# A change to a kernel

A Trainium2 kernel in raw Bass. Each change is traced through the code before it is run; then its result is given, and at the end why.

## The inputs

From the reference program:

~~~python
kernel_name = 'mk_decoder_preln_d1_seqx_r4_067e12'
~~~

The reference program's inputs, by name, type and shape:

~~~text
x: float32 [1, 2048, 256]
ctx_768: float32 [1, 1601, 192]
L0_attn_in_proj_w: float32 [1024, 256]
L0_attn_conv_w: float32 [512, 4]
L0_attn_conv_b: float32 [512]
L0_attn_x_proj_w: float32 [48, 512]
L0_attn_dt_proj_w: float32 [512, 16]
L0_attn_dt_proj_b: float32 [512]
L0_attn_A_log: float32 [512, 16]
L0_attn_D: float32 [512]
L0_attn_out_proj_w: float32 [256, 512]
L0_attn_norm_w: float32 [256]
L0_attn_ffn_w1: float32 [1024, 256]
L0_attn_ffn_b1: float32 [1024]
L0_attn_ffn_w2: float32 [256, 1024]
L0_attn_ffn_b2: float32 [256]
L0_attn_ffn_norm_w: float32 [256]
L0_xattn_Wq: float32 [256, 256]
L0_xattn_bq: float32 [256]
L0_xattn_Wk: float32 [192, 256]
L0_xattn_bk: float32 [256]
L0_xattn_Wv: float32 [192, 256]
L0_xattn_bv: float32 [256]
L0_xattn_Wo: float32 [256, 256]
L0_xattn_bo: float32 [256]
L0_ffn_norm_gamma: float32 [256]
L0_ffn_slot_norm_gamma: float32 [256]
L0_ffn_slot_embeds: float32 [8, 128, 256]
L0_ffn_w1: float32 [8, 256, 1024]
L0_ffn_b1: float32 [8, 1024]
L0_ffn_w2: float32 [8, 1024, 256]
L0_ffn_b2: float32 [8, 256]
~~~

## The kernel

This version passes the check below. Parts that the changes do not touch are left out, as marked.

~~~python
from contextlib import ExitStack
import concourse.bass as bass
from concourse import mybir
F32 = mybir.dt.float32
BF16 = mybir.dt.bfloat16
ALU = mybir.AluOpType
ACT = mybir.ActivationFunctionType
AX = mybir.AxisListType.X
P = 128
T = 2048
DM = 256
DK = DM // P
DI = 512
DB = DI // P
# ... lines 15 to 17 left out
FH = 1024
FB = FH // P
NH, HD = 16, 16
KV = 1601
KB = -(-KV // P)
# ... lines 23 to 26 left out
C = 512
NC = T // C
CT = C // P
TT = T // P
EARLY_LATE = [(0, TT - CT), (TT - CT, TT)]
# ... lines 32 to 45 left out
DP = DB // 2
# ... lines 47 to 53 left out
TERMS = [(0, 0), (0, 1), (1, 0), (1, 1), (0, 2), (2, 0)]
XR = len(TERMS) * HD
KCOLS = [(o, min(512, KV - o)) for o in range(0, KV, 512)]
KSENT = DK * len(TERMS)
# ... lines 58 to 66 stand in the diff
    return sum(len(m) for m in K_MARKS[:j]) + K_MARKS[j].index(what) + K_MARKS[j].count(what)
def q_count(c, what, k=DK - 1):
    marks = Q_MARKS[c]
    return sum(len(m) for m in Q_MARKS[:c]) + marks.index(what) + (k + 1 if marks.count(what) > 1 else 1)
CH = {}
_at = 0
for _n, _w in (("conv_w", DB * TAPS), ("conv_b", DB), ("dt_b", DB), ("a_log", DB * NS), ("skip", DB),
               ("ffn_b1", FB), ("bq", DK), ("bk", DK), ("moe_b1", NE * FB)):
# ... lines 75 to 77 left out
def decoder_layer(nc, x_d, ctx_d, win_d, xproj_d, dtw_d, wout_d, w1_d, w2_d, wq_d, wk_d, wv_d, wo_d,
                  chan_d, scales_d, rows_d, slots_d, mw1_d, mw2_d, mb2_d, out_d, bc_scratch, kx_d, qx_d, vx_d):
    with ExitStack() as ctx:
# ... lines 81 to 139 left out
        vx = a.take(KB, NH, 2 * HD)
# ... lines 141 to 158 left out
        gate = m.take(FB, C)
# ... lines 160 to 162 left out
        w2 = m.take(FB, DM)
# ... lines 164 to 198 left out
        kf = Stack(hsum_at).take(DK, 512)
        ksq = Stack(h1_at).take(DK, 512)
# ... lines 201 to 211 left out
        xat = [xat_loop, xat_loop, xat_tail, xat_tail]
        qf_loop = Stack(a0t_at).take(DK, C)
        qf = [qf_loop, qf_loop, Stack(zs_at).take(DK, C), Stack(zs_at + DB * C).take(DK, C)]
# ... lines 215 to 245 left out
        hid = e2.take(2, FB, P)
# ... lines 247 to 257 left out
        for n in range(NW):
            e4 = Stack(at_slots if n == 0 else at_lg + (n - 1) * (DK * FH + FB * DM))
            mw.append((e4.take(DK, FH), e4.take(FB, DM)))
        e5 = Stack(at_slots + NE * DM)
        junk4 = e5.take(NE, DM)
        S = {name: sem(name) for name in """
            x_first w_first w_mamba consts prep_act prep_dve mamba_done
st1 ve1 rs1 a0_ready a0t_ps a0t_ready z_ps u_ps u_raw z_ready hist_in conv_step u_ready
            xdbl_ps xdbl_ready bc_stored b_even b_odd c_even c_odd dt_ps head_ready sp_in sp_act sp_step delta_ready
            du_ready da_ready dbu_ready scan_done carry_done hc_ready pair_ready y_acc skip_done
            yz_ready op_ps hsum_ready ss1 ms1 rms1 h1_ready h1t_ps h1t_ready ff1_ps g_ready ff2_ps
            r_ready ss2 ms2 rms2 rn_ready x1_ready
            w_attn w_out w_ffn row_out k_ps k_act kr_ready kx_out kx_in v_ps vx_ready vx_out vx_init
            st2  ve3 rs3 xa_ready xat_ps q_act q_ps qr_ready qp_done qx_out qx_in
# ... lines 272 to 308 left out
        def _(sp):
# ... lines 310 to 325 left out
            def store_keys(j, n):
                o, w = KCOLS[j]
                sp.wait_ge(S["k_act"], k_count(j, "kp%d" % n))
                for r, (_, b) in enumerate(TERMS):
                    if b == n:
                        for k in range(DK):
                            sp.dma_start(kx_d[HD * r:HD * r + HD, HALF * k:HALF * k + HALF, o:o + w],
                                         kp[n][:, k, 0:w]).then_inc(S["kx_out"], 16)
            def store_values(v):
                b, nb = VPAIRS[v]
                if v and v % 2 == 0:
                    sp.wait_ge(S["vx_out"], 16 * v)
                sp.wait_ge(S["vx_ready"], v + 1)
                sp.dma_start(vx_d[:, b:b + nb, :], vst[v % VST][:, 0:nb].rearrange("p b h d -> p b (h d)")).then_inc(S["vx_out"], 16)
            def store_queries(c, n):
                for r, (b, _) in enumerate(TERMS):
                    if b == n:
                        for k in range(DK):
                            sp.dma_start(qx_d[c, HD * r:HD * r + HD, HALF * k:HALF * k + HALF, :],
                                         qp[c][n][:, k, :]).then_inc(S["qx_out"], 16)
            def load_queries(c):
                sp.wait_ge(S["qx_out"], 16 * KSENT * (c + 1))
                landed = S["qx_in"] if c else S["kx_in"]
                sp.dma_start(qx[0:XR, c], qx_d[c, 0:XR, :, :]).then_inc(landed, 16)
                sp.dma_start(qx[XR:XR + 1, c], qx_d[c, XR:XR + 1, :, :]).then_inc(landed, 16)
            def load_ffn():
                sp.wait_ge(S["vx_out"], 16 * len(VPAIRS))
                sp.wait_ge(S["kx_out"], 16 * KSENT * len(KCOLS))
                sp.wait_ge(S["row_out"], 16 * (NC + 1))
                sp.dma_start(wout, wout_d).then_inc(S["w_out"], 16)
# ... lines 356 to 393 stand in the diff
                c, n = q // NS, q % HP * BG
                sp.dma_start(flat(bg[:, q % 2]), bc_scratch[c:c + 1, n:n + BG, :].rearrange("o n t -> o (n t)").to_broadcast([P, BG * C])).then_inc(b_in[q % 2], 16)
            def load_c(q):
                if q >= 2:
# ... lines 398 to 405 left out
            for c in range(NC):
                sp.wait_ge(S["bc_stored"], c * 16 + 16)
                for i in range(NS):
                    load_b(c * NS + i)
                    if c or i:
                        load_c(c * NS + i - 1)
                    if i == 10 and c + 1 < NC:
                        store_bc(c + 1)
                    keys_and_values_out(c * NS + i)
# ... lines 415 to 420 stand in the diff
            load_queries(0)
            load_queries(1)
            sp.dma_start(wo, wo_d).then_inc(S["w_attn"], 16)
            sp.wait_ge(S["mamba_done"], ENGINES)
            sp.dma_start(se, slots_d).then_inc(S["w_slots"], 16)
            for c in range(2, NC):
                for n in range(3):
                    sp.wait_ge(S["qp_done"], 3 * (c - 2) + n + 1)
                    store_queries(c, n)
# ... lines 430 to 454 left out
        def _(pool):
# ... lines 456 to 492 left out
            def key_rest(j, n):
                pool.wait_ge(S["k_act"], k_count(j, "kp1" if n else "ksq"))
                w = KCOLS[j][1]
                pool.tensor_tensor(kf[:, :, 0:w], kf[:, :, 0:w], kp[n][:, :, 0:w], ALU.subtract).then_inc(S["kr_ready"], 1)
            def query_root(c):
                pool.wait_ge(S["ve3"], c + 1)
                rsqrt(rstd[:, c * CT:c * CT + CT], ve[:, c * CT:c * CT + CT], CT).then_inc(S["rs3"], 1)
            def query_rest(c, n):
                pool.wait_ge(S["q_act"], q_count(c, "qp1" if n else "qsq"))
                pool.tensor_tensor(flat(qf[c]), flat(qf[c]), flat(qp[c][n]), ALU.subtract).then_inc(S["qr_ready"], 1)
# ... lines 503 to 508 left out
            pool.memset(zero_row[0:NH, :], 0.0).then_inc(S["vx_init"], 1)
            layer_norm_root(0)
            for c in range(NC):
# ... lines 512 to 539 stand in the diff
            query_root(2)
            second_root(NC - 1)
            pool.wait_ge(S["rms2"], NC)
            pool.sem_inc(S["mamba_done"], 1)
            query_root(3)
# ... lines 545 to 557 left out
        def _(act):
# ... lines 559 to 583 left out
            def step_input(c, p):
                h = c * DP + p
                if h:
                    act.wait_ge(S["du_ready"], h)
                for x in range(DP):
                    d = DP * p + x
                    act.wait_ge(S["dt_ps"], h * DP + x + 1)
                    act.activation(sp_exp[:, x], work(x), ACT.Abs, bias=ch("dt_b")[:, d:d + 1]).then_inc(S["sp_act"], 1)
                    act.activation(delta[:, d], work(x), ACT.Relu, bias=ch("dt_b")[:, d:d + 1]).then_inc(S["sp_in"], 1)
# ... lines 593 to 600 left out
            def head_decays(c, p):
                h = c * DP + p
                act.wait_ge(S["delta_ready"], h + 1)
# ... lines 604 to 627 left out
            def first_squares(c):
                for i in range(CT):
                    act.wait_ge(S["hsum_ready"], c * 2 + i // 2 + 1)
# ... lines 631 to 635 left out
            def hidden(c, f0):
                for f in range(f0, f0 + 2):
                    act.wait_ge(S["ff1_ps"], c * FB + f + 1)
                    act.activation(gate[:, f], work(f), ACT.Gelu,
                                   bias=ch("ffn_b1")[:, f:f + 1]).then_inc(S["g_ready"], 1)
            def second_squares(c):
                for i in range(CT):
                    act.wait_ge(S["r_ready"], c * 2 + i // 2 + 1)
                    act.activation(junk[:, i], h1[:, i], ACT.Square, accum_out=sq3[:, i:i + 1]).then_inc(S["ss2"], 1)
# ... lines 645 to 651 stand in the diff
                for k in range(DK):
                    act.wait_ge(S["k_ps"], DK * j + k + 1)
                    if k and j == len(KCOLS) - 1:
                        act.wait_ge(S["v_ps"], len(VPAIRS))
                    act.activation(kf[:, k, 0:w], work(k)[:, 0:w], ACT.Identity, bias=ch("bk")[:, k:k + 1]).then_inc(S["k_act"], 1)
                act.wait_ge(S["k_act"], k_count(j, "kf"))
                act.activation(kp[0][:, :, 0:w], kf[:, :, 0:w], ACT.Copy).then_inc(S["k_act"], 1)
                act.activation(ksq[:, :, 0:w], kf[:, :, 0:w], ACT.Square).then_inc(S["k_act"], 1)
            def key_part(j, n):
                w = KCOLS[j][1]
                act.wait_ge(S["kr_ready"], 2 * j + n)
                act.activation(kp[n][:, :, 0:w], kf[:, :, 0:w], ACT.Copy).then_inc(S["k_act"], 1)
            def key_lengths(j):
                w = -(-KCOLS[j][1] // P) * NH
                act.wait_ge(S["kn_ps"], j + 1)
                act.activation(n_all[:, j * 4 * NH:j * 4 * NH + w], ps[:, 7, 0:w], ACT.Copy).then_inc(S["k_act"], 1)
            def values(v):
                b, nb = VPAIRS[v]
# ... lines 670 to 672 left out
                if v >= VST:
                    act.wait_ge(S["vx_out"], 32 * ((v - VST) // 2 + 1))
# ... lines 675 to 680 left out
            def turned_query(c):
                if c:
                    act.wait_ge(S["q_act"], q_count(c - 1, Q_MARKS[c - 1][-1]))
                for k in range(DK):
                    act.wait_ge(S["xat_ps"], c * DK + k + 1)
                    act.activation(xat[c][:, k], query_bank(c, 2, k), ACT.Copy).then_inc(S["q_act"], 1)
            def query_parts(c):
                if c < 2:
                    act.wait_ge(S["skip_done"], (NC - 1) * DP)
                    act.wait_ge(S["du_ready"], (NC - 1) * DP)
                if c == 1:
                    act.wait_ge(S["qx_out"], 16 * KSENT)
                for k in range(DK):
                    act.wait_ge(S["q_ps"], c * DK + k + 1)
                    act.activation(qf[c][:, k], query_bank(c, 4, k), ACT.Identity, bias=ch("bq")[:, k:k + 1]).then_inc(S["q_act"], 1)
                act.wait_ge(S["q_act"], q_count(c, "qf"))
                if c < 2:
                    act.activation(flat(qp[c][0]), flat(qf[c]), ACT.Copy).then_inc(S["q_act"], 1)
                act.activation(flat(xat[c]), flat(qf[c]), ACT.Square).then_inc(S["q_act"], 1)
            def query_part(c, n):
                act.wait_ge(S["qr_ready"], 2 * c + n)
                act.activation(flat(qp[c][n]), flat(qf[c]), ACT.Copy).then_inc(S["q_act"], 1)
            def query_lengths(c):
                act.wait_ge(S["qn_ps"], c + 1)
                at_col = NK + c * CT * NH
                act.activation(n_all[:, at_col:at_col + CT * NH], ps[:, 7 if c < 2 else 2, 0:CT * NH], ACT.Copy).then_inc(S["q_act"], 1)
# ... lines 707 to 715 left out
            step_input(0, 0)
# ... lines 717 to 719 left out
            decays(0)
            for c in range(NC):
                more = c + 1 < NC
# ... lines 723 to 743 stand in the diff
                            gate_input(c + 1, d)
                        for d in range(i - 14, i - 12):
# ... lines 746 to 752 stand in the diff
                    if i == 23 and more:
                        step_exp(c + 1, 0)
# ... lines 755 to 789 stand in the diff
            first_squares(NC - 1)
            turned_h1(NC - 1)
            for f in range(0, FB, 2):
                hidden(NC - 1, f)
            turned_query(2)
            second_squares(NC - 1)
            query_parts(2)
            query_lengths(2)
            act.wait_ge(S["ss2"], NC * CT)
            act.sem_inc(S["mamba_done"], 1)
            turned_query(3)
            query_parts(3)
            query_lengths(3)
# ... lines 803 to 855 left out
            for x in range(NE):
                if x >= 2:
                    act.wait_ge(S["eo_ps"], x - 1)
                for f in range(FB):
                    if f % 4 == 0:
                        act.wait_ge(S["h_ps"], 2 * x + f // 4 + 1)
                    act.activation(hid[:, x % 2, f], ps[:, 2 * (x % 2) + f // 4, tok(f % 4)], ACT.Gelu,
                                   bias=ch("moe_b1")[:, x * FB + f:x * FB + f + 1]).then_inc(S["hid_ready"], 1)
        @block.vector
        def _(dve):
# ... lines 866 to 924 left out
            def step_size(c, p):
                h = c * DP + p
                half = flat(delta[:, DP * p:DP * p + DP])
                dve.wait_ge(S["sp_in"], h * DP + DP)
                dve.wait_ge(S["sp_step"], h * 3 + 3)
                dve.tensor_tensor(half, half, flat(sp_cor), ALU.add).then_inc(S["delta_ready"], 1)
            def step_channels(c, p):
                h = c * DP + p
                dve.wait_ge(S["delta_ready"], h + 1)
# ... lines 934 to 963 left out
            def gated(c, p):
                h = c * DP + p
                dve.wait_ge(S["y_acc"], (h + 1) * HP)
                dve.wait_ge(S["z_ready"], c * DB + DP * (p + 1))
                half = flat(zs[:, c % 2, DP * p:DP * p + DP])
                dve.tensor_tensor(half, banks(0, DP), half, ALU.mult).then_inc(S["yz_ready"], 1)
            def first_residual(c, b):
                dve.wait_ge(S["op_ps"], c * 2 + b + 1)
                if c == 0 and b == 0:
                    dve.wait_ge(S["k_act"], k_count(len(KCOLS) - 1, "kp2"))
                dve.tensor_tensor(flat(hsum[:, 2 * b:2 * b + 2]), work(b), flat(a0[:, c % 3, 2 * b:2 * b + 2]),
                                  ALU.add).then_inc(S["hsum_ready"], 1)
# ... lines 976 to 991 left out
            def second_norm(c):
                dve.wait_ge(S["rms2"], c + 1)
                for i in range(CT):
                    dve.scalar_tensor_tensor(h1[:, i], h1[:, i], rstd3[:, i:i + 1], scales[:, 1, :],
                                             ALU.mult, ALU.mult).then_inc(S["rn_ready"], 1)
            def mamba_out(c):
                dve.wait_ge(S["rn_ready"], c * CT + CT)
                dve.tensor_tensor(xtile(c * CT, CT), xtile(c * CT, CT), h1, ALU.add).then_inc(S["x1_ready"], 1)
            def query_stats(c):
                dve.wait_ge(S["x1_ready"], c + 1)
                for t in range(c * CT, c * CT + CT):
                    dve.bn_stats(stat[:, t, :], xt[:, t, :]).then_inc(S["st2"], 1)
            def query_variance(c):
                t0, t1 = c * CT, c * CT + CT
                dve.wait_ge(S["st2"], 2 * t0 + CT)
                for t in range(t0, t1):
                    dve.bn_aggr(mv[:, t, :], stat[:, t, :]).then_inc(S["st2"], 1)
                dve.wait_ge(S["st2"], 2 * t1)
                dve.tensor_scalar(ve[:, t0:t1], mv[:, t0:t1, 1], 1e-5, None, ALU.add).then_inc(S["ve3"], 1)
            def normed_query(c):
                if c == 0:
                    dve.wait_ge(S["z_ready"], NC * DB)
                else:
                    dve.wait_ge(S["xat_ps"], c * DK)
                dve.wait_ge(S["rs3"], c + 1)
                for i in range(CT):
                    t = c * CT + i
                    dve.tensor_scalar(xa[c][:, i], xt[:, t, :], mv[:, t, 0:1], rstd[:, t:t + 1],
                                      ALU.subtract, ALU.mult).then_inc(S["xa_ready"], 1)
            def between(c, i):
                more = c + 1 < NC
                if c == 0:
                    if i == 1:
                        norm_stats(1)
                    if i == 2:
                        norm_moments(1)
# ... lines 1028 to 1061 stand in the diff
                        norm_stats(c + 2)
                    if i == 16:
                        norm_moments(c + 2)
# ... lines 1065 to 1081 stand in the diff
                    if i == 25:
                        step_rest(c + 1, 0)
                    if i == 26:
                        step_sum(c + 1, 0)
# ... lines 1086 to 1109 left out
            gated(NC - 1, 1)
            second_residual(NC - 2)
            second_mean(NC - 2)
            for b in range(2):
                first_residual(NC - 1, b)
            second_norm(NC - 2)
            mamba_out(NC - 2)
# ... lines 1117 to 1119 left out
            query_stats(2)
            query_variance(2)
            normed_query(2)
            dve.wait_ge(S["k_act"], k_count(len(KCOLS) - 1, "lengths"))
# ... lines 1124 to 1131 left out
            second_norm(NC - 1)
            mamba_out(NC - 1)
            dve.wait_ge(S["x1_ready"], NC)
            dve.sem_inc(S["mamba_done"], 1)
            query_stats(3)
            query_variance(3)
            normed_query(3)
            dve.wait_ge(S["q_act"], q_count(NC - 1, "lengths"))
# ... lines 1140 to 1156 left out
            for c in range(2, NC):
                dve.wait_ge(S["q_act"], q_count(c, "lengths"))
                for n in range(3):
                    dve.tensor_copy(flat(qp[c][n]), flat(qf[c])).then_inc(S["qp_done"], 1)
                    if n < 2:
                        dve.wait_ge(S["qp_done"], 3 * (c - 2) + n + 1)
                        dve.tensor_tensor(flat(qf[c]), flat(qf[c]), flat(qp[c][n]), ALU.subtract).then_inc(S["qr_ready"], 1)
# ... lines 1164 to 1234 left out
            early, late = EARLY_LATE
# ... lines 1236 to 1239 left out
            for t in range(*late):
                dve.bn_stats(stat[:, t, :], xt[:, t, :]).then_inc(S["st5"], 1)
            token_moments(*late)
# ... lines 1243 to 1246 left out
            token_mean_square(1, *late)
            normed_tokens(4, early[1])
            token_scale(1, *late)
            normed_tokens(*late)
# ... lines 1251 to 1285 left out
        def _(pe):
# ... lines 1287 to 1296 left out
            def key_lengths(j):
                o, w = KCOLS[j]
                pe.wait_ge(S["k_act"], k_count(j, "ksq"))
                for b in range(0, w, P):
                    n = min(P, w - b)
                    for k in range(DK):
                        at_col = b // P * NH + k * HALF
                        last = mm(ps[0:n, 7, at_col:at_col + HALF], ksq[:, k, b:b + n], sel[:, :], start=True, stop=True)
                last.then_inc(S["kn_ps"], 1)
            def values(v):
                b0, nb = VPAIRS[v]
# ... lines 1308 to 1314 left out
            def keys_and_values(i):
                if i == 1:
                    pe.wait_ge(S["sp_in"], DP)
                    keys(0)
                if i == 10:
                    pe.wait_ge(S["u_raw"], 2 * DB)
                    key_lengths(0)
# ... lines 1322 to 1331 stand in the diff
                if i == 23:
                    pe.wait_ge(S["sp_in"], DB + DP)
                    key_lengths(2)
                if 24 <= i < 30:
                    if i == 25:
                        pe.wait_ge(S["k_act"], k_count(2, "lengths"))
# ... lines 1338 to 1353 left out
            def project_query(c):
                if c == 0:
                    pe.wait_ge(S["w_out"], 16 * 2)
                for k in range(DK):
                    for x in range(DK):
                        if k == 0:
                            pe.wait_ge(S["q_act"], q_count(c, "xat", x))
                        last = mm(query_bank(c, 4, k), wq[:, x, tok(k)], xat[c][:, x], start=(x == 0), stop=(x == DK - 1))
                    last.then_inc(S["q_ps"], 1)
            def query_lengths(c):
                pe.wait_ge(S["q_act"], q_count(c, "qsq"))
                for i in range(CT):
                    for k in range(DK):
                        at_col = i * NH + k * HALF
# ... lines 1368 to 1387 stand in the diff
                    pe.wait_ge(S["sp_in"], (c - 1) * DB + DB)
                for k in range(DK):
                    for i in range(CT):
                        if k == 0:
# ... lines 1392 to 1404 left out
            def gates(c, d):
                if d < 2:
                    pe.wait_ge(S["u_raw"], c * DB + DP + d + 1)
                    if c == 1:
                        pe.wait_ge(S["k_act"], k_count(1, "kf"))
                    if c >= 2:
                        pe.wait_ge(S["hsum_ready"], (c - 2) * 2 + d + 1)
# ... lines 1412 to 1421 left out
            def step_input(c, p):
                if p == 0:
                    pe.wait_ge(S["xdbl_ready"], c + 1)
                    pe.wait_ge(S["z_ready"], c * DB + DB)
                    if c == 1:
                        pe.wait_ge(S["k_act"], k_count(2, "kf"))
                    if c >= 2:
                        pe.wait_ge(S["h1t_ready"], (c - 2) * DK + DK)
                else:
                    pe.wait_ge(S["sp_in"], c * DB + DP)
                    if c == 0:
                        pe.wait_ge(S["k_act"], k_count(0, "kf"))
                    if c == 1:
                        pe.wait_ge(S["vx_ready"], len(VPAIRS))
                        pe.wait_ge(S["k_act"], k_count(len(KCOLS) - 1, "lengths"))
# ... lines 1437 to 1446 left out
            def add_states(j):
                if j in SUMMED:
                    pe.wait_ge(S["pair_ready"], SUMMED.index(j) + 1)
# ... lines 1450 to 1453 left out
                        last = mm(bank(x), ident[:, :], state(2 * j + s)[:, x], start=False,
                                  stop=(j % HP == HP - 1 and (j in SUMMED or s == 1)))
                last.then_inc(S["y_acc"], 1)
            def out_project(c, i):
# ... lines 1458 to 1465 stand in the diff
                    if c + 1 < NC:
                        pe.wait_ge(S["sp_in"], (c + 1) * DB + DB)
                for d in range(DB):
                    last = mm(work(i // 2)[:, part(i % 2)], zs[:, c % 2, d, tok(i)], wout[:, d],
                              start=(d == 0), stop=(d == DB - 1))
                if i % 2:
                    last.then_inc(S["op_ps"], 1)
            def turn_h1(c):
# ... lines 1474 to 1480 stand in the diff
                            pe.wait_ge(S["h1_ready"], c * CT + i + 1)
                        last = turn(work(k)[:, tok(i)], h1[:, i, tok(k)])
                    last.then_inc(S["h1t_ps"], 1)
            def hidden(c, f):
                if f == 0:
                    if c == 0:
                        pe.wait_ge(S["w_ffn"], 16 * 2)
                    pe.wait_ge(S["h1t_ready"], c * DK + DK)
                    if c + 2 < NC:
# ... lines 1490 to 1495 stand in the diff
            def ffn_out(c, i, h):
                acc = work(i // 2)[:, part(i % 2)]
# ... lines 1498 to 1503 stand in the diff
                    if i % 2:
                        last.then_inc(S["ff2_ps"], 1)
            turn_input(0)
# ... lines 1507 to 1512 left out
            step_input(0, 0)
            pe.wait_ge(S["w_mamba"], 16 * 3)
            pe.wait_ge(S["prep_dve"], 2 + DB)
            pe.wait_ge(S["w_attn"], 16 * 3)
            for c in range(NC):
# ... lines 1518 to 1547 stand in the diff
                        hidden(c - 1, i - 23)
                        hidden(c - 1, i - 22)
                    if i in (30, 31) and c and more:
                        ffn_out(c - 1, i - 30, 0)
                        ffn_out(c - 1, i - 30, 1)
                    if c == 0:
                        keys_and_values(i)
                    if c == 1 and i == 1:
                        pe.wait_ge(S["vx_ready"], len(VPAIRS))
# ... lines 1557 to 1571 stand in the diff
            turn_h1(NC - 1)
            for f in range(FB):
                hidden(NC - 1, f)
            turn_query(2)
            for s in range(2 * CT):
                ffn_out(NC - 1, s // 2, s % 2)
# ... lines 1578 to 1580 left out
            query_lengths(2)
            pe.wait_ge(S["q_act"], q_count(2, "lengths"))
            turn_query(3)
            project_query(3)
            query_lengths(3)
# ... lines 1586 to 1595 left out
            pe.wait_ge(S["kx_in"], 16 * 5)
# ... lines 1597 to 1626 left out
            def attend(c, v, first):
# ... lines 1628 to 1634 left out
                for x in range(G):
                    last = mm(ps[2 * HD * x:2 * HD * x + 2 * HD, 6 + g % 2, :], vx[0:n, b, G * g + x, :],
# ... lines 1637 to 1747 left out
            for x in range(NE + 1):
                if x < NE:
                    pe.wait_ge(S["slt_ready"], x + 1)
                    pe.wait_ge(w_exp[x % NW], 32 * (x // NW + 1))
                    if x >= 2:
                        pe.wait_ge(S["hid_ready"], FB * (x - 1))
                    for f in range(FB):
# ... lines 1755 to 1759 left out
                if x >= 1:
# ... lines 1761 to 1764 left out
                    for f in range(FB):
                        pe.wait_ge(S["hid_ready"], FB * y + f + 1)
                        mm(acc, hid[:, y % 2, f], mw[y % NW][1][:, f], start=(f == 0), stop=False)
                    mm(acc, ones[0:1, :], b2[0:1, y, :], start=False, stop=True).then_inc(S["eo_ps"], 1)
            for t in range(TT):
                if t >= 8:
                    pe.wait_ge(S["res_ready"], t - 7)
                if t == 0:
                    pe.wait_ge(S["hid_ready"], FB * NE)
# ... lines 1774 to 1780 left out
def kernel(x, ctx_768, L0_attn_in_proj_w, L0_attn_conv_w, L0_attn_conv_b, L0_attn_x_proj_w, L0_attn_dt_proj_w,
# ... lines 1782 to 1797 left out
    ins = {
# ... lines 1799 to 1819 left out
        "mw2": np.asarray(L0_ffn_w2).reshape(NE, FB, P, DM).transpose(0, 2, 1, 3),
# ... lines 1821 to 1830 left out
    vx = nc.dram_tensor("vx_scratch", (P, KB, NH * 2 * HD), F32, kind="Internal").ap()
    decoder_layer(nc, *args, out, scratch, kx, qx, vx)
    r = run(nc, [arrays], core_ids=[0])
    return r.results[0]["out"].reshape(1, T, DM)
~~~

## The check

Each version is built for the chip and then run in the instruction-level simulator with its race detector on. The run must end, and the outputs must be finite and agree with the reference within bounds. A version can fail by a data race, a semaphore race, a deadlock, NaN or inf, wrong values, a read of memory that it has not written, or a refusal by the build. The simulator fills memory that was never written with NaN and refuses most reads of bytes that still belong to an earlier tile.

## Change 1, to the kernel above

~~~diff
--- before.py
+++ after.py
@@ -58,9 +58,9 @@
 NK = KB * NH
 VPAIRS = [(b, min(2, KB - b)) for b in range(0, KB, 2)]
 VST = 3
-K_MARKS = [["kf", "kf", "kp0", "ksq", "kp1", "kp2", "lengths"]] * 3 + [["kf", "kf", "kp0", "ksq", "kp1", "lengths", "kp2"]]
-Q_MARKS = [["xat", "xat", "qf", "qf", "qp0", "qsq", "qp1", "qp2", "lengths"],
-           ["xat", "xat", "qf", "qf", "qp0", "qsq", "qp1", "lengths", "qp2"],
+K_MARKS = [["kf", "kf", "kp0", "ksq", "kp1", "kp2", "lengths"]] * 2 + [["kf", "kf", "kp0", "ksq", "kp1", "lengths", "kp2"]] * 2
+Q_MARKS = [["xat", "xat", "qf", "qf", "qp0", "qsq", "lengths", "qp1", "qp2"],
+           ["xat", "xat", "qf", "qf", "qp0", "qsq", "lengths", "qp1", "qp2"],
            ["xat", "xat", "qf", "qf", "qsq", "lengths"],
            ["xat", "xat", "qf", "qf", "qsq", "lengths"]]
 def k_count(j, what):
@@ -356,38 +356,37 @@
                 for dst, src in ((w1, w1_d), (w2, w2_d)):
                     sp.dma_start(dst, src).then_inc(S["w_ffn"], 16)
             def keys_and_values_out(q):
-                if q in (4, 9, 12):
-                    store_keys((4, 9, 12).index(q), 0)
-                if q in (5, 9, 13):
-                    store_keys((5, 9, 13).index(q), 1)
-                if q in (6, 10, 14):
-                    store_keys((6, 10, 14).index(q), 2)
+                if q in (4, 9, 14):
+                    store_keys((4, 9, 14).index(q), 0)
+                if q in (5, 10, 15):
+                    store_keys((5, 10, 15).index(q), 1)
+                if q in (6, 11, 16):
+                    store_keys((6, 11, 16).index(q), 2)
                 if q in (14, 15, 16):
                     store_values(2 * q - 28)
                     store_values(2 * q - 27)
                 if q == 17:
                     store_values(6)
-                if q in (17, 18, 19):
-                    store_keys(3, q - 17)
+                if q == 18:
+                    store_keys(3, 0)
                 if q == 19:
+                    store_keys(3, 1)
+                if q == 20:
+                    store_keys(3, 2)
                     load_ffn()
             def queries_out(q):
                 if q == 0:
                     sp.wait_ge(S["hist_in"], NC)
                     sp.dma_start(wq, wq_d).then_inc(S["w_out"], 16)
-                if q in (6, 11):
-                    sp.wait_ge(S["q_act"], q_count(q // 11, "qp0"))
-                    store_queries(q // 11, 0)
-                if q in (7, 12):
-                    sp.wait_ge(S["q_act"], q_count(q // 12, "qp1"))
-                    store_queries(q // 12, 1)
                 if q in (8, 13):
-                    sp.wait_ge(S["q_act"], q_count(q // 13, "qp2"))
-                    store_queries(q // 13, 2)
-                if q == 14:
-                    sp.wait_ge(S["delta_ready"], NC * DP)
-                    sp.wait_ge(S["vx_out"], 16 * len(VPAIRS))
-                    sp.dma_start(vx.rearrange("p b h d -> p b (h d)"), vx_d).then_inc(S["kx_in"], 16)
+                    sp.wait_ge(S["q_act"], q_count(q // 13, "qp0"))
+                    store_queries(q // 13, 0)
+                if q in (10, 15):
+                    sp.wait_ge(S["q_act"], q_count(q // 15, "qp1"))
+                    store_queries(q // 15, 1)
+                if q == 11:
+                    sp.wait_ge(S["q_act"], q_count(0, "qp2"))
+                    store_queries(0, 2)
             def load_b(q):
                 if q >= 2:
                     sp.wait_ge(S["dbu_ready"], 2 * BG * (q - 1))
@@ -415,6 +414,11 @@
                     if c == NC - 1:
                         queries_out(i)
             load_c(NC * NS - 1)
+            sp.wait_ge(S["q_act"], q_count(1, "qp2"))
+            store_queries(1, 2)
+            sp.wait_ge(S["delta_ready"], NC * DP)
+            sp.wait_ge(S["vx_out"], 16 * len(VPAIRS))
+            sp.dma_start(vx.rearrange("p b h d -> p b (h d)"), vx_d).then_inc(S["kx_in"], 16)
             sp.wait_ge(S["y_acc"], NC * NP)
             sp.dma_start(kx[0:XR], kx_d[0:XR, :, :]).then_inc(S["kx_in"], 16)
             sp.dma_start(kx[XR:XR + 1], kx_d[XR:XR + 1, :, :]).then_inc(S["kx_in"], 16)
@@ -512,28 +516,28 @@
                 for i in range(NU):
                     w = c * NU + i
                     scan_input(w)
-                    if c == 0 and i in (3, 13, 21):
-                        key_rest((3, 13, 21).index(i), 0)
-                    if c == 0 and i in (6, 16, 23):
-                        key_rest((6, 16, 23).index(i), 1)
-                    if c == 1 and i in (0, 2):
-                        key_rest(3, i // 2)
+                    if c == 0 and i in (5, 15, 25):
+                        key_rest((5, 15, 25).index(i), 0)
+                    if c == 0 and i in (8, 18, 28):
+                        key_rest((8, 18, 28).index(i), 1)
+                    if c == 1 and i in (2, 5):
+                        key_rest(3, i // 5)
                     if c == NC - 1:
-                        if i in (2, 10):
-                            query_root(i // 10)
-                        if i in (9, 18):
-                            query_rest(i // 18, 0)
-                        if i in (11, 20):
-                            query_rest(i // 20, 1)
+                        if i in (4, 16):
+                            query_root(i // 16)
+                        if i in (15, 26):
+                            query_rest(i // 26, 0)
+                        if i in (18, 29):
+                            query_rest(i // 29, 1)
                     if w % 2 == 0 and w // 2 - 2 in SUMMED:
                         add_pair(w // 2 - 2)
-                    if i == 2 and c == 0:
+                    if i == 5 and c == 0:
                         layer_norm_root(1)
-                    if i == 5 and c >= 2:
+                    if i == (7 if c + 1 < NC else 9) and c >= 2:
                         second_root(c - 2)
-                    if i == 15 and c >= 1:
+                    if i == (17 if c + 1 < NC else 14) and c >= 1:
                         first_root(c - 1)
-                    if i == 18 and c + 2 < NC:
+                    if i == 19 and c + 2 < NC:
                         layer_norm_root(c + 2)
             second_root(NC - 2)
             first_root(NC - 1)
@@ -645,7 +649,7 @@
             def key_parts(j):
                 w = KCOLS[j][1]
                 if j:
-                    act.wait_ge(S["k_act"], k_count(j - 1, "lengths"))
+                    act.wait_ge(S["k_act"], k_count(j - 1, K_MARKS[j - 1][-1]))
                     act.wait_ge(S["kx_out"], 16 * KSENT * j)
                 else:
                     act.wait_ge(S["row_out"], 16 * (NC + 1))
@@ -723,21 +727,21 @@
                 for i in range(NU):
                     if c * NU + i + 1 < NW_ALL:
                         decays(c * NU + i + 1)
-                    if i == 3 and c >= 2:
+                    if i == (3 if more else 5) and c >= 2:
                         second_squares(c - 2)
-                    if i == 4:
+                    if i == (4 if more else 5):
                         step_input(c, 1)
-                    if i == 5:
+                    if i == (5 if more else 6):
                         step_exp(c, 1)
                         step_log(c, 1)
                     if i == 6 and more:
                         turned_input(c + 1)
-                    if i == 9:
+                    if i == (9 if more else 10):
                         head_decays(c, 1)
                     if i in (8, 10) and more:
                         conv_input(c + 1, i - 8)
                         conv_input(c + 1, i - 7)
-                    if i == 13 and c:
+                    if i == (13 if more else 10) and c:
                         first_squares(c - 1)
                     if i in (14, 16) and more:
                         for d in range(i - 14, i - 12):
@@ -746,7 +750,7 @@
                             channel(c + 1, d)
                     if i == 18 and more:
                         rank_b_c(c + 1)
-                    if i == 20 and c:
+                    if i == (20 if more else 16) and c:
                         turned_h1(c - 1)
                     if i == 22 and more:
                         step_input(c + 1, 0)
@@ -755,35 +759,35 @@
                         step_log(c + 1, 0)
                     if i in (24, 26, 28, 30) and c and more:
                         hidden(c - 1, i - 24)
-                    if i in (22, 24, 26, 28) and not more:
-                        hidden(c - 1, i - 22)
+                    if i in (17, 19, 21, 24) and not more:
+                        hidden(c - 1, 2 * (17, 19, 21, 24).index(i))
                     if c == 0:
-                        if i in (2, 12, 20, 31):
-                            key_parts((2, 12, 20, 31).index(i))
-                        if i in (5, 15, 22):
-                            key_part((5, 15, 22).index(i), 1)
-                        if i in (8, 17, 24):
-                            key_part((8, 17, 24).index(i), 2)
-                        if i in (11, 19, 24):
-                            key_lengths((11, 19, 24).index(i))
+                        if i in (2, 12, 21, 31):
+                            key_parts((2, 12, 21, 31).index(i))
+                        if i in (5, 15, 25):
+                            key_part((5, 15, 25).index(i), 1)
+                        if i in (8, 18, 28):
+                            key_part((8, 18, 28).index(i), 2)
+                        if i in (11, 18, 25):
+                            key_lengths((11, 18, 25).index(i))
                         if i >= 25:
                             values(i - 25)
                     if c == 1:
-                        if i in (1, 3):
-                            key_part(3, i // 2 + 1)
+                        if i in (2, 5):
+                            key_part(3, i // 5 + 1)
                         if i == 2:
                             key_lengths(3)
                     if c == NC - 1:
-                        if i in (6, 15):
-                            turned_query(i // 15)
-                        if i in (8, 17):
-                            query_parts(i // 17)
-                        if i in (10, 19):
-                            query_part(i // 19, 1)
-                        if i in (14, 19):
-                            query_lengths(i // 19)
-                        if i in (12, 21):
-                            query_part(i // 21, 2)
+                        if i in (11, 20):
+                            turned_query(i // 20)
+                        if i in (12, 23):
+                            query_parts(i // 23)
+                        if i in (14, 25):
+                            query_lengths(i // 25)
+                        if i in (15, 26):
+                            query_part(i // 26, 1)
+                        if i in (18, 29):
+                            query_part(i // 29, 2)
                     if i == 28 and more:
                         head_decays(c + 1, 0)
             second_squares(NC - 2)
@@ -1028,34 +1032,35 @@
                         norm_variance(1)
                     if i == 4:
                         normed_input(1)
-                if i == 2 and c >= 2:
+                late = 0 if more else 1
+                if i == 2 and c:
+                    gated(c - 1, 1)
+                if i == 2 + 2 * late and c >= 2:
                     second_residual(c - 2)
-                if i == 3 and c:
-                    gated(c - 1, 1)
-                if i == 4 and c >= 2:
+                if i == 4 + 2 * late and c >= 2:
                     second_mean(c - 2)
-                if i == 6:
+                if i == 6 + late:
                     step_rounded(c, 1)
-                    if c >= 2:
-                        second_norm(c - 2)
-                if i == 7:
+                if i == 6 + 2 * late and c >= 2:
+                    second_norm(c - 2)
+                if i == 7 + late:
                     step_rest(c, 1)
-                    if c >= 2:
-                        mamba_out(c - 2)
-                if i == 8:
+                if i == 7 + 2 * late and c >= 2:
+                    mamba_out(c - 2)
+                if i == 8 + late:
                     step_sum(c, 1)
                     step_size(c, 1)
-                if i == 9:
+                if i == 9 + late:
                     step_channels(c, 1)
-                if i == 10:
+                if i == 10 + late:
                     step_heads(c, 1)
                 if i in (9, 10, 11, 12) and more:
                     convolution(c + 1, i - 9)
                 if i == 13 and more:
                     conv_keep(c + 1)
-                if i in (12, 13) and c:
-                    first_residual(c - 1, i - 12)
-                if i == 14 and c:
+                if i in (12 - 4 * late, 13 - 4 * late) and c:
+                    first_residual(c - 1, i - 12 + 4 * late)
+                if i == 14 - 3 * late and c:
                     first_mean(c - 1)
                 if c + 2 < NC:
                     if i == 15:
@@ -1065,17 +1070,17 @@
                         norm_variance(c + 2)
                     if i == 20:
                         normed_input(c + 2)
-                if i == 17 and c:
+                if i == 17 - 3 * late and c:
                     first_norm(c - 1)
-                if i == 19:
+                if i == 18:
                     gated(c, 0)
                 if c == NC - 1:
-                    if i in (0, 8):
-                        query_stats(i // 8)
-                    if i in (1, 9):
-                        query_variance(i // 9)
-                    if i in (4, 12):
-                        normed_query(i // 12)
+                    if i in (0, 12):
+                        query_stats(i // 12)
+                    if i in (1, 13):
+                        query_variance(i // 13)
+                    if i in (5, 16):
+                        normed_query(i // 16)
                 if more:
                     if i == 24:
                         step_rounded(c + 1, 0)
@@ -1322,10 +1327,10 @@
                 if i == 11:
                     pe.wait_ge(S["k_act"], k_count(0, "lengths"))
                     keys(1)
-                if i == 18:
+                if i == 17:
                     pe.wait_ge(S["z_ready"], 2 * DB)
                     key_lengths(1)
-                if i == 19:
+                if i == 18:
                     pe.wait_ge(S["xdbl_ready"], 2)
                     pe.wait_ge(S["k_act"], k_count(1, "lengths"))
                     keys(2)
@@ -1368,20 +1373,21 @@
                         last = mm(ps[:, 7 if c < 2 else 2, at_col:at_col + HALF], xat[c][:, k, tok(i)], sel[:, :], start=True, stop=True)
                 last.then_inc(S["qn_ps"], 1)
             def queries(i):
-                if i == 5:
-                    pe.wait_ge(S["sp_in"], NC * DB)
+                if i == 10:
+                    pe.wait_ge(S["hsum_ready"], 2 * (NC - 1))
                     turn_query(0)
-                if i == 7:
+                if i == 11:
                     project_query(0)
                 if i == 13:
-                    pe.wait_ge(S["hsum_ready"], 2 * (NC - 1))
                     query_lengths(0)
-                if i == 14:
-                    pe.wait_ge(S["q_act"], q_count(0, "lengths"))
+                if i == 19:
+                    pe.wait_ge(S["g_ready"], (NC - 2) * FB + 4)
                     turn_query(1)
-                if i == 16:
+                if i == 22:
+                    pe.wait_ge(S["g_ready"], (NC - 2) * FB + 6)
                     project_query(1)
-                if i == 18:
+                if i == 24:
+                    pe.wait_ge(S["g_ready"], (NC - 2) * FB + 8)
                     query_lengths(1)
             def turn_input(c):
                 if c:
@@ -1458,8 +1464,6 @@
                 if i == 0:
                     if c == 0:
                         pe.wait_ge(S["w_out"], 16)
-                    if c == NC - 2:
-                        pe.wait_ge(S["q_act"], q_count(0, "qf"))
                     pe.wait_ge(S["yz_ready"], c * DP + DP)
                     if c + 2 < NC:
                         pe.wait_ge(S["u_raw"], (c + 2) * DB + DB)
@@ -1474,7 +1478,7 @@
                 if c + 2 < NC:
                     pe.wait_ge(S["xdbl_ready"], c + 3)
                 elif c == NC - 2:
-                    pe.wait_ge(S["q_act"], q_count(1, "lengths"))
+                    pe.wait_ge(S["q_act"], q_count(0, "lengths"))
                 for k in range(DK):
                     for i in range(CT):
                         if k == 0:
@@ -1490,6 +1494,8 @@
                         pe.wait_ge(S["sp_in"], (c + 2) * DB + DP)
                 if f >= 2:
                     pe.wait_ge(S["g_ready"], c * FB + f - 1)
+                if c == NC - 2 and f in (4, 6):
+                    pe.wait_ge(S["q_act"], q_count(1, "xat" if f == 4 else "qf"))
                 for k in range(DK):
                     last = mm(work(f), w1[:, k, tok(f)], h1t[:, k], start=(k == 0), stop=(k == DK - 1))
                 last.then_inc(S["ff1_ps"], 1)
@@ -1498,6 +1504,8 @@
                 for f in range(h * FB // 2, (h + 1) * FB // 2):
                     if i == 0 and f == 0:
                         pe.wait_ge(S["g_ready"], c * FB + FB)
+                    if i == 2 and f == 0 and c == NC - 2:
+                        pe.wait_ge(S["q_act"], q_count(1, "lengths"))
                     mm(acc, gate[:, f, tok(i)], w2[:, f], start=(f == 0), stop=False)
                 if h:
                     last = mm(acc, ones[0:1, :], rows[0:1, 0, :], start=False, stop=True)
@@ -1518,30 +1526,35 @@
                 more = c + 1 < NC
                 for i in range(NU):
                     w = c * NU + i
-                    if i < 2 and c >= 2:
-                        ffn_out(c - 2, 2 + i, 0)
-                        ffn_out(c - 2, 2 + i, 1)
+                    if i == 3 and more:
+                        step_input(c, 1)
+                    if i == (19 if more else 15) and c:
+                        turn_h1(c - 1)
                     if i in (3, 19):
                         skip(c, i // 16)
                     if w >= 3 and w % 2:
                         add_states((w - 3) // 2)
-                    if i == 3:
+                    if i < 2 and c >= 2:
+                        ffn_out(c - 2, 2 + i, 0)
+                        ffn_out(c - 2, 2 + i, 1)
+                    if i == 4 and not more:
                         step_input(c, 1)
                     if i == 5 and more:
                         turn_input(c + 1)
                     if i in (7, 9) and more:
                         channels(c + 1, i - 7)
                         channels(c + 1, i - 6)
-                    if i in (10, 11) and c:
+                    if i in (10, 11) and c and more:
                         out_project(c - 1, 2 * i - 20)
                         out_project(c - 1, 2 * i - 19)
+                    if i in (6, 7) and not more:
+                        out_project(c - 1, 2 * i - 12)
+                        out_project(c - 1, 2 * i - 11)
                     if i in (13, 15) and more:
                         gates(c + 1, i - 13)
                         gates(c + 1, i - 12)
                     if i == 17 and more:
                         rank_b_c(c + 1)
-                    if i == 19 and c:
-                        turn_h1(c - 1)
                     if i == 21 and more:
                         step_input(c + 1, 0)
                     if i in (23, 25, 27, 29) and c and more:
@@ -1557,15 +1570,15 @@
                         key_lengths(3)
                     if not more:
                         queries(i)
-                        if i in (21, 23, 25, 27):
-                            hidden(c - 1, i - 21)
-                            hidden(c - 1, i - 20)
-                        if i >= 29:
-                            ffn_out(c - 1, i - 29, 0)
-                            ffn_out(c - 1, i - 29, 1)
+                        if i in (16, 18, 20, 23):
+                            f = 2 * (16, 18, 20, 23).index(i)
+                            hidden(c - 1, f)
+                            hidden(c - 1, f + 1)
+                        if i in (25, 26, 28, 29):
+                            s = (25, 26, 28, 29).index(i)
+                            ffn_out(c - 1, s, 0)
+                            ffn_out(c - 1, s, 1)
             add_states(NC * NP - 1)
-            ffn_out(NC - 2, 3, 0)
-            ffn_out(NC - 2, 3, 1)
             pe.wait_ge(S["r_ready"], 2 * (NC - 1))
             for i in range(CT):
                 out_project(NC - 1, i)
~~~

### Trace

1. Hunks in order.
 - `K_MARKS`, `Q_MARKS`: `lengths` precedes `kp2` for j=2, and precedes `qp1` for c=0,1.
 - SP: key stores at q 4..20, query stores at 8, 10, 11, 13, 15 and after the loop; the `vx` load moves after the loop.
 - Pool: `key_rest`, `query_root`, `query_rest` and the roots move.
 - ACT: `key_parts` waits on `K_MARKS[j - 1][-1]`; last-chunk work is moved.
 - DVE: `late` shifts; `gated` at i=2 and 18.
 - PE: `key_lengths(1)` at 17 and `keys(2)` at 18; `queries` gets new waits; `out_project`, `turn_h1`, `hidden`, `ffn_out` are moved; one wait goes and several are added.

2. Do the marks match ACT order? j=0: 2, 5, 8, 11. j=1: 12, 15, then at 18 `key_part(.,2)` comes before `key_lengths`. j=2: 21, at 25 part 1 then lengths, at 28 part 2. j=3: 31; c=1 i=2 gives part `2//5+1=1` then lengths, i=5 gives part 2. All four match the table. Queries: c=0 at 11, 12, 14, 15, 18 and c=1 at 20, 23, 25, 26, 29: xat, qf, qp0, qsq, lengths, qp1, qp2. They match.

3. Can `kf` or `ksq` be overwritten early at j=3? `key_parts(3)` waits for kp2 of j=2 (count 21), and that copy waited `kr_ready` 6, after Pool's last subtraction. `ksq` is read by PE; ACT's `key_lengths(2)` at 25 waited `kn_ps` 3. Had the wait stayed on `"lengths"` (20), it would have missed kp2; `K_MARKS[j - 1][-1]` covers it.

4. Key cycle at chunk 0. PE 17: `rank_b_c(1)`, then `key_lengths(1)` waits `z_ready` 8; ACT handles the gates at 14 and 16. PE 18: `keys(2)` waits `xdbl_ready` 2 and lengths(1), both ACT 18. ACT 18's part 2 needs `kr_ready` 4 from Pool 18, which needs kp1(1), ACT 15. PE 21 waits kf(2): ACT 21 needs `keys(2)` and `kx_out` 16*12*2, whose last store is SP q=11 after ACT 18. No back edge. PE 25 waits lengths(2) at ACT 25, after Pool 25, after ksq(2) at ACT 21. This closes.

5. Can SP starve the scan? `load_b(q)` serves steps 2q and 2q+1. At q=11 SP waits for ACT 18 with B through step 23 and C through 21. At q=14 it waits for ACT 21, then values(1) at ACT 26, with C through 27. At q=15: ACT 28, C through 29. At q=16: kp2(2) at ACT 28, then values(5) at ACT 30, C through 31. ACT 31's `key_parts(3)` waits for 36 sends; the last is at q=16. q=19 and 20 wait for c=1 i=2 and 5 (steps 34, 37) with B to 39 and 41. `out_project(0)` needs `w_out` at step 42, and q=20 is past by then. In chunk 3: q=8 needs ACT 12 (B 17, C 15); 10 needs 15; 11 needs 18 (C 21); 13 needs 23 (C 25); 15 needs 26 (C 29). The final C load precedes the wait on qp2(1), ACT 29. No starvation.

6. Pool roots later than their DVE readers? `layer_norm_root(1)` is at Pool 5, its `normed_input(1)` at DVE 4; `second_root` 7 against DVE 6, and 9 against 8. Pool must run one step ahead. Its `key_rest(0, 0)` at 5 needs ACT 2 only. The depth of the scan-input buffers is in left-out lines. `second_root` at Pool 5 against `second_norm` at DVE 6 had no such lead, so this rests on a depth of at least two, which `bg[:, q % 2]` with two steps per load permits but does not prove. The remaining roots: first 17/17 and 14/14, query 4/5 and 16/16, layer norm 19/20. They ask for less.

7. `gated` earlier. `gated(c, 0)` at DVE 18 waits `y_acc` (2c+1)*8; `add_states(7)` of the chunk is at PE 17, possibly behind Pool's `add_pair` at 18. Pool 18 carries `key_rest(1,1)` or `query_rest(0,1)`, each waiting ACT 15. `gated(c-1, 1)` at DVE 2 needs PE 1 and Pool 2; at c=1 Pool 2 waits ksq(3), ACT 31 of chunk 0. This closes. The semaphore, not the position, orders the PSUM read.

8. Last chunk, first half. PE 4 `step_input(3,1)`, ACT 5 reads it, ACT 6 logs, DVE 7, 8, 9 finish, and ACT 10 `head_decays` needs `delta_ready` from DVE 9. PE 6 `out_project(2,0)` waits `yz_ready` 6 (DVE 2) and `sp_in` 16 (ACT 5). DVE 8 and 9 read both outputs; ACT 10 squares; DVE 11, Pool 14, DVE 14; PE 15 `turn_h1(2)`; ACT 16. DVE can reach 14 since PE's adds through 13 freed states 106 and 107 of steps up to 109. No cycle.

9. The removed `qf` wait: query work now comes after `out_project(2)`. `turn_query(0)` at PE 10 waits `hsum_ready` 6, so DVE has read `op_ps` output; PE itself already passed `sp_in` 16, which was the old wait. Replaced transitively.

10. Bank reuse in queries. `query_bank` and `work` are defined in left-out lines; lengths use bank 7 for c<2. `turn_h1(2)` waits lengths(0), so query 0 has left its banks.
 - `turn_query(1)` at PE 19 waits `g_ready` 20, gates 0..3, ACT 19.
 - hidden 4 at PE 20 waits xat(1), ACT 20.
 - `project_query(1)` at 22 waits 22, ACT 21.
 - hidden 6 at 23 waits qf(1), ACT 23.
 - `query_lengths(1)` at 24 waits 24, ACT 24.
 - ffn starts at 25; tile 2 at 28 waits lengths(1), ACT 25.
 Each wait names an ACT step no later than PE's following one, and every alternation is guarded in both directions. No deadlock, and a collision would need a bank map these waits do not fit.

11. `xat_loop`, `qf_loop`, `qp`. `turned_query(1)` waits qp2(0); ACT's lengths copy before it waited `qn_ps` 1, so PE finished the squares. `query_parts(1)` waits `qx_out` 192; the 6+4+2=12 sends of query 0 are issued by q=11. SP sends query 1 only after qp0(1), behind that wait, so the count cannot be met by other sends. Pool's `query_rest(c,0)` waits qsq, after both ACT reads of `qf`.

12. x1 and xa. `mamba_out(1)` at DVE 9, stats at 12, variance 13, root Pool 16, normed at DVE 16 after `xat_ps` 2 (PE 10), turned at PE 19. `query_stats(0)` at 0 needs chunk 0's `mamba_out`, at chunk 2 i=7. Fine.

13. Moved `vx` load: same waits, same `kx_in`. Its five increments (vx, kx twice, qx twice) still meet `16 * 5`. What later overwrites the looped `qp` bytes is left out; `load_queries(1)` still waits for all 24 sends. Tail: the two removed `ffn_out(NC - 2, 3, .)` calls now run at PE 29, before `r_ready` 6 is awaited, so DVE's `second_residual(2)` has its input.

14. Weighing: no fault met. The riskiest access is `project_query(1)` followed by hidden 6 in shared banks, closed by `pe.wait_ge(S["q_act"], q_count(1, "xat" if f == 4 else "qf"))`. The remaining doubt is the unseen buffer depth of step 6 and the unseen aliases of step 13. The forecast is a pass.

Verdict before the run: it passes the check (chance of passing: 82 in 100).

### Result

The version passed the check. It also gave the right result on a Trainium2 chip.

## Why change 1 passed

A near version deadlocked:

~~~text
DeadlockException: Deadlock detected!
simulate(): machine quiescent with 36 timeline(s) still parked — deadlock:
  core 0 I-1521: parked on SemWait { wait: SyncWait { sync_type: semaphore, id: 127, ant_name: Some("dt_ps"), wait_mode: sem_ge_imm, wait_value: Some(5), wait_reg: None }, receive_overhead_ns: 8 }
  core 0 I-159: parked on SemWait { wait: SyncWait { sync_type: semaphore, id: 165, ant_name: Some("k_act"), wait_mode: sem_ge_imm, wait_value: Some(17), wait_reg: None }, receive_overhead_ns: 0 }
[cut]
~~~

From that version to this one:

~~~diff
--- before.py
+++ after.py
@@ -763,6 +763,6 @@
                         hidden(c - 1, 2 * (17, 19, 21, 24).index(i))
                     if c == 0:
-                        if i in (2, 12, 22, 31):
-                            key_parts((2, 12, 22, 31).index(i))
+                        if i in (2, 12, 21, 31):
+                            key_parts((2, 12, 21, 31).index(i))
                         if i in (5, 15, 25):
                             key_part((5, 15, 25).index(i), 1)
~~~

The tightest place is key block 2 against the next chunk's step input, and it holds by order on the ACT queue. In chunk 0, PE at i=21 runs `step_input(1, 0)`, which waits `k_count(2, "kf")`: 7 + 7 + 2 = 16 on `k_act`. Only that call then supplies `dt_ps` 5. ACT at i=22 runs `step_input(c + 1, 0)`, whose first `dt_ps` wait is `h * DP + x + 1` = 2·2 + 0 + 1 = 5.

In this version `if i in (2, 12, 21, 31)` puts `key_parts(2)` one step earlier, so both `kf` marks are issued before that wait.

In the near version `key_parts(2)` sits at i=22. The `step_input` call stands above it in the same loop body, so ACT parks on `dt_ps` 5 with the `kf` activations behind it, while PE waits for them. The message prints exactly `dt_ps` with value 5. Its other printed wait, `k_act` 17, is `k_count(2, "kp0")`, likely SP's `store_keys(2, 0)`, a victim. PE's wait on 16 is not among the printed lines and is likely under the cut.

The rule comes from the code and the message. An engine's queue goes in order, so a producer placed behind its own consumer's wait never runs.

The trace in hindsight. The forecast was right. Step 4 decided it with "PE 21 waits kf(2): ACT 21", but it never named ACT's `dt_ps` wait at i=22, the other half of the narrow edge; step 14 ranked another access as riskiest.

Step 3 is false in "it would have missed kp2": `key_parts(3)` also waits `kx_out` 16·12·3 = 576. That total needs the `kp2` sends of block 2, and these wait for `k_act` 21.

Step 6 rested on an unseen buffer depth, step 10 on an unseen bank map and step 13 on unseen aliases. The pass settles them for the simulator, and the chip run gave the right result.

To carry over. When work is moved by loop index between engines that wait on each other, compare the order of calls inside one index too: a producer must be issued before any wait on its engine that depends on it through another engine.
